# Hyperbolic graph layer followed by a sparse edge-message layer with dense fallback

A Trainium2 kernel in Tile, and a series of changes to it. Each change is traced through the code, then its result is given.

For each of 22 row blocks, `layer0` loads a slab of the adjacency, accumulates its product with `y` in PSUM on TensorE, and takes the slab's signs on ScalarE. `keys` and the generator `extract` turn those signs into edge tiles: a selection matrix `R`, neighbour indices `J` and gathered edge values `V`. `layer0_end` finishes the first layer for a chunk of blocks and stores destination features into the DRAM `table`; `fetch` gathers rows of `table` into a ring of seven `dd` buffers, and `messages` applies Gelu and sums per node. `node` and `finish` generators, advanced by `step`, do the update and two layer norms out of the `fin` pool. The scheduler derives the waits from the accesses of tiles and of `table`, and a flag computed at the end selects a dense recomputation if the edge lists overflowed.

## The inputs

The reference program's inputs, by name, type and shape:

~~~text
x: float32 [2708, 128]
adj: float32 [2708, 2708]
L0_gnn_W: float32 [128, 128]
L1_gnn_msg_w: float32 [128, 256]
L1_gnn_msg_b: float32 [128]
L1_gnn_upd_w: float32 [128, 256]
L1_gnn_upd_b: float32 [128]
L1_gnn_ln_w: float32 [128]
L1_gnn_ln_b: float32 [128]
~~~

## The kernel

This version passes the check below.

~~~python
from contextlib import ExitStack
import numpy as np
import concourse.bass as bass
import concourse.tile as tile
from concourse import mybir
from concourse.masks import make_identity
from concourse._compat import with_exitstack
F32 = mybir.dt.float32
U32 = mybir.dt.uint32
BF16 = mybir.dt.bfloat16
I32 = mybir.dt.int32
AF = mybir.ActivationFunctionType
OP = mybir.AluOpType
AX = mybir.AxisListType
P = 128
BALL_EPS = 1e-5
MIN_NORM = 1e-15
DEN_EPS = 1e-10
LN_EPS = 1e-5
MAGIC = 1597463007.0
FAR = 6.103033
BREAKS = (11, 18)
CHUNKS = [(0, 13), (13, 18), (18, 22)]
PARTS = (0, 1, 2, 2)
GROUPS = [(0, 8), (8, 6), (14, 4), (18, 2), (20, 2)]
EARLY = 8
FETCH = 14
SPLIT, BITS = 13, 16
RING = 7
def group_of(b):
    if b == 0:
        return [
            [(0, 1, 8), (1, 2, 8)],
            [(2, 4, 8), (4, 6, 4), (6, 8, 4)],
            [(8, 10, 4), (10, 13, 4), (13, 14, 4), (14, 16, 4)],
            [(16, 19, 4), (19, 22, 4)],
        ]
    if b == 1:
        return [[(0, 4, 4), (4, 8, 2), (8, 13, 2), (13, 22, 2)]]
    return [[(0, 4, 2 if b < 9 else 1), (4, 13, 1), (13, 22, 1)]]
TILES = [6, 6, 5, 3, 8, 7, 5, 5, 4, 4, 4, 4, 4, 3, 3, 4, 3, 3, 3, 3, 3, 3, 3, 2, 1]
LATE = [0, 0, 2, 3, 3, 3, 2, 2, 2, 2, 2, 2, 2, 1, 1, 2, 1, 1, 2, 2, 2, 2, 2, 1, 1]
SPAN = 8192.0
def lists():
    out, t, c = [], 0, 0
    for b in range(22):
        for groups in group_of(b):
            n, late = TILES[len(out)], LATE[len(out)]
            wa = 8 * sum(g[2] for g in groups if g[0] < SPLIT)
            wb = 8 * sum(g[2] for g in groups if g[0] >= SPLIT)
            wa, wb = wa + 8 * (wa > 0), wb + 8 * (wb > 0)
            out.append((b, groups, c, wa, wb, t, n, late))
            t += n
            c += wa + wb
    return out, t, c
@with_exitstack
def hyperbolic_then_message_kernel(
    ctx: ExitStack,
    tc: tile.TileContext,
    adj: bass.AP,
    adj_t: bass.AP,
    x_nm: bass.AP,
    x_t: bass.AP,
    pack: bass.AP,
    table: bass.AP,
    out: bass.AP,
):
    nc = tc.nc
    N, D = adj.shape[0], P
    assert N % 2 == 0
    NB = (N + P - 1) // P
    NP = NB * P
    rows = [min(P, N - b * P) for b in range(NB)]
    full = NB if rows[-1] == P else NB - 1
    LISTS, NT, NC = lists()
    CMAX = max(v[3] + v[4] for v in LISTS)
    NL = len(LISTS)
    TMAX = max(TILES)
    const = ctx.enter_context(tc.tile_pool(name="const", bufs=1))
    big = ctx.enter_context(tc.tile_pool(name="big", bufs=1))
    sc = ctx.enter_context(tc.tile_pool(name="sc", bufs=1))
    ps = ctx.enter_context(tc.tile_pool(name="ps", bufs=2, space=bass.MemoryType.PSUM))
    pk = const.tile([P, pack.shape[1]], F32, name="pk")
    nc.scalar.dma_start(pk, pack)
    w0_sb, wT, rowvec, o = pk[:, :D], pk[:, D : 5 * D].rearrange("p (i d) -> p i d", d=D), {}, 5 * D
    for name in ("ub", "lw", "lb", "mbr"):
        rowvec[name] = pk[:, o : o + D]
        o += D
    mb, dg = pk[:, o : o + 1], pk[:, o + 1 : o + 1 + NB]
    xT = big.tile([P, NP], F32, name="xT")
    x_sb = big.tile([P, NB, D], F32, name="x_sb")
    for q, (to, of) in enumerate(((xT, x_t), (x_sb.rearrange("p b d -> p (b d)"), x_nm))):
        for h in range(2):
            s = slice(h * NP // 2, (h + 1) * NP // 2)
            nc.sync.dma_start(to[:, s], of[:, s])
    ident = const.tile([P, P], F32, name="ident")
    make_identity(nc, ident)
    ones = const.tile([P, P], F32, name="ones")
    nc.gpsimd.memset(ones, 1.0)
    nhalf = const.tile([P, 1], F32, name="nhalf")
    nc.gpsimd.memset(nhalf, -0.5)
    ones_b = const.tile([P, P], BF16, name="ones_b")
    nc.gpsimd.memset(ones_b, 1.0)
    tri = const.tile([P, P], BF16, name="tri")
    nc.gpsimd.affine_select(
        tri, ones_b, pattern=[[1, P]], compare_op=OP.is_gt, fill=0.0, base=0, channel_multiplier=-1
    )
    loose = dict(allow_small_or_imprecise_dtypes=True)
    iota = const.tile([P, TMAX * P], F32, name="iota")
    nc.gpsimd.iota(iota, pattern=[[1, TMAX * P]], base=0, channel_multiplier=0, **loose)
    iotaN = const.tile([P, P], F32, name="iotaN")
    nc.gpsimd.tensor_scalar(iotaN, iota[:, :P], float(N), 1.0, op0=OP.mult, op1=OP.add)
    nc.gpsimd.tensor_scalar_add(iota, iota, 0.5)
    place = const.tile([P, TMAX], F32, name="place")
    nc.gpsimd.iota(place, pattern=[[P, TMAX]], base=1, channel_multiplier=1, **loose)
    nc.gpsimd.tensor_scalar(place, place, SPAN, float(BITS * P), op0=OP.mult, op1=OP.add)
    zs = []
    for i in range(2):
        z = const.tile([P, CMAX + 1], F32, name=f"z{i}")
        nc.gpsimd.iota(z[:, 0:1], pattern=[[0, 1]], base=0, channel_multiplier=1, **loose)
        nc.gpsimd.tensor_scalar(z[:, 0:1], z[:, 0:1], float(N), 1.0, op0=OP.mult, op1=OP.add)
        zs.append(z)
    key = const.tile([P, BITS], I32, name="key")
    nc.gpsimd.iota(key, pattern=[[-1, BITS]], base=127 + 23, channel_multiplier=0)
    nc.vector.tensor_scalar(key, key, 23, None, op0=OP.logical_shift_left)
    kd = const.tile([P, BITS, P], BF16, name="kd")
    nc.gpsimd.affine_select(
        kd,
        key.bitcast(F32).unsqueeze(2).to_broadcast([P, BITS, P]),
        pattern=[[0, BITS], [-1, P]],
        compare_op=OP.is_equal,
        fill=0.0,
        base=0,
        channel_multiplier=1,
    )
    mrow = const.tile([1, 4, P], BF16, name="mrow")
    nc.gpsimd.iota(mrow, pattern=[[0, 4], [-1, P]], base=P, channel_multiplier=0, **loose)
    R = big.tile([P, NT, P], F32, name="R")
    J = const.tile([P, NT], U32, name="J")
    V = const.tile([P, NT], F32, name="V")
    rid = const.tile([P, NT], F32, name="rid")
    top = const.tile([P, NC], F32, name="top")
    limit = const.tile([P, NT], F32, name="limit")
    nc.gpsimd.memset(limit, N - 1.0)
    for _, _, _, wa, wb, t0, n, late in LISTS:
        if n > late:
            nc.gpsimd.memset(limit[:, t0 : t0 + n - late], SPLIT * P - 1.0)
    deg = const.tile([P, NL, 3], F32, name="deg")
    nc.gpsimd.memset(deg, 0.0)
    oe = const.tile([P, NL, 2], F32, name="oe")
    signs = const.tile([P, NB], F32, name="signs")
    poss = const.tile([P, NL], F32, name="poss")
    cap = const.tile([P, NL], F32, name="cap")
    least = const.tile([P, NL], F32, name="least")
    for l, (_, _, _, wa, wb, _, n, late) in enumerate(LISTS):
        nc.gpsimd.memset(cap[:, l : l + 1], float(n * P))
        nc.gpsimd.memset(least[:, l : l + 1], float((n - late) * P if wa and wb else 0))
    of_block = {b: [l for l, v in enumerate(LISTS) if v[0] == b] for b in range(NB)}
    def gather(o, src, at):
        nc.gpsimd.indirect_dma_start(
            out=o, out_offset=None, in_=src, in_offset=bass.IndirectOffsetOnAxis(ap=at, axis=0)
        )
    mx = big.tile([P, NB, D], F32, name="mx")
    y = big.tile([P, NB, D + 2], F32, name="y")
    nom = big.tile([P, NB, D + 2], F32, name="nom")
    def bank(name, bufs=2):
        return ps.tile([P, 512], F32, name=name, bufs=bufs)
    def flat(t):
        return t.rearrange("p b d -> p (b d)")
    def wide(t, n):
        return t.unsqueeze(1).to_broadcast([P, n, D])
    count = [0]
    def cols(n):
        count[0] += 1
        return sc.tile([P, NB], F32, name=f"c{count[0]}")[:, :n]
    def rsqrt(v, n, pool=None, two=False):
        if two:
            h, t, o = (sc.tile([P, 2, NB], F32, name=f"two{k}")[:, :, :n] for k in range(3))
            h = h.bitcast(I32)
        elif pool is None:
            h, t, o = cols(n).bitcast(I32), cols(n), cols(n)
        else:
            h = pool.tile([P, n], I32, name="rh")
            t = pool.tile([P, n], F32, name="rt")
            o = pool.tile([P, n], F32, name="ro")
        nc.vector.tensor_scalar(h, v.bitcast(I32), 1, None, op0=OP.arith_shift_right)
        nc.vector.tensor_scalar(o.bitcast(I32), h, -1.0, MAGIC, op0=OP.mult, op1=OP.add)
        for _ in range(3):
            nc.vector.tensor_mul(t, o, o)
            nc.vector.scalar_tensor_tensor(t, t, -0.5, v, op0=OP.mult, op1=OP.mult)
            nc.vector.scalar_tensor_tensor(o, t, 1.5, o, op0=OP.add, op1=OP.mult)
        return o
    def root(ss, n):
        a, o = cols(n), cols(n)
        nc.vector.tensor_scalar_max(a, ss, MIN_NORM * MIN_NORM)
        q = rsqrt(a, n)
        nc.vector.tensor_mul(o, a, q)
        return o, q
    def artanh(v, n):
        z, zz, p, a, b = (cols(n) for _ in range(5))
        nc.vector.tensor_scalar_min(z, v, 1.0 - BALL_EPS)
        nc.vector.tensor_scalar(a, z, -1.0, 1.0, op0=OP.mult, op1=OP.add)
        nc.vector.reciprocal(a, a)
        nc.vector.scalar_tensor_tensor(b, z, 1.0, a, op0=OP.add, op1=OP.mult)
        nc.scalar.activation(b, b, AF.Ln)
        nc.vector.tensor_mul(zz, z, z)
        nc.vector.tensor_scalar_mul(p, zz, 1.0 / 15)
        for k in (13, 11, 9, 7, 5, 3):
            nc.vector.scalar_tensor_tensor(p, p, 1.0 / k, zz, op0=OP.add, op1=OP.mult)
        nc.vector.scalar_tensor_tensor(p, p, 1.0, z, op0=OP.add, op1=OP.mult)
        nc.vector.scalar_tensor_tensor(p, z, 0.25, p, op0=OP.is_lt, op1=OP.mult)
        nc.vector.scalar_tensor_tensor(a, z, 0.25, b, op0=OP.is_ge, op1=OP.mult)
        nc.vector.scalar_tensor_tensor(p, a, 0.5, p, op0=OP.mult, op1=OP.add)
        return p
    def touch(func, after):
        nc.scalar.activation(cols(1), after[:, 0:1], func)
    stream = ctx.enter_context(tc.tile_pool(name="stream", bufs=2))
    small = ctx.enter_context(tc.tile_pool(name="small", bufs=2))
    edge = ctx.enter_context(tc.tile_pool(name="edge", bufs=2))
    fin = ctx.enter_context(tc.tile_pool(name="fin", bufs=4))
    ss_x, ss_m = cols(NB), cols(NB)
    touch(AF.Ln, ones)
    quads = [(g, min(4, NB - g)) for g in range(0, NB, 4)]
    for g, n in quads:
        mp = bank("kx")
        for k in range(n):
            s = slice((g + k) * P, (g + k + 1) * P)
            nc.tensor.matmul(mp[:, k * P : (k + 1) * P], lhsT=xT[:, s], rhs=w0_sb, start=True, stop=True)
        setup = nc.scalar.copy(flat(mx[:, g : g + n, :]), mp[:, : n * P])
        t = small.tile([P, 4, D], F32, name="work", bufs=3)
        nc.vector.tensor_mul(t[:, :n, :], mx[:, g : g + n, :], mx[:, g : g + n, :])
        nc.vector.tensor_reduce(ss_m[:, g : g + n], t[:, :n, :], axis=AX.X, op=OP.add)
    for b in range(NB):
        t = small.tile([P, D], F32, name="junk")
        setup = nc.scalar.activation(t, x_sb[:, b, :], AF.Square, accum_out=ss_x[:, b : b + 1])
    xn, xq = root(ss_x, NB)
    ax = artanh(xn, NB)
    nc.vector.tensor_mul(ax, ax, xq)
    touch(AF.Tanh, ax)
    mxn, mxq = root(ss_m, NB)
    a, th, u, v, c = (cols(NB) for _ in range(5))
    nc.vector.tensor_mul(a, ax, mxn)
    nc.scalar.activation(u, a, AF.Exp, scale=-2.0)
    nc.scalar.activation(th, a, AF.Tanh)
    nc.vector.tensor_scalar_add(v, u, 1.0)
    nc.vector.reciprocal(v, v)
    nc.vector.tensor_mul(v, v, v)
    nc.vector.scalar_tensor_tensor(v, u, 4.0, v, op0=OP.mult, op1=OP.mult)
    nc.vector.tensor_scalar_max(v, v, BALL_EPS)
    nc.vector.reciprocal(v, v)
    nc.vector.tensor_mul(c, th, mxq)
    nc.vector.scalar_tensor_tensor(c, v, 2.0, c, op0=OP.mult, op1=OP.mult)
    nc.vector.memset(y[:, :, D + 1 : D + 2], 1.0)
    nc.vector.tensor_scalar(y[:, :, D], v, 2.0, -1.0, op0=OP.mult, op1=OP.add)
    for g, n in quads:
        nc.vector.tensor_mul(
            y[:, g : g + n, :D], mx[:, g : g + n, :], c[:, g : g + n].unsqueeze(2).to_broadcast([P, n, D])
        )
    both = sc.tile([P, 2, NB], F32, name="both")
    ss, sp = both[:, 0], both[:, 1]
    products = []
    def layer0(b):
        aT = stream.tile([P, NB, P], F32, name="aT")
        nc.sync.dma_start(aT, adj_t[b])
        sgn = stream.tile([P, NB, P], BF16, name="sgn")
        nc.scalar.activation(sgn, aT, AF.Sign, accum_out=signs[:, b : b + 1])
        op = bank("mp", 3)
        for j in range(NB):
            if j in BREAKS:
                yield
            p = nc.tensor.matmul(
                op[:, : D + 2], lhsT=aT[:, j, :], rhs=y[:, j, :], start=(j == 0), stop=(j == NB - 1)
            )
        products.append(p)
        nc.vector.scalar_tensor_tensor(
            nom[:, b, :], y[:, b, :], dg[:, b : b + 1], op[:, : D + 2], op0=OP.mult, op1=OP.add
        )
        v, t = nom[:, b, :D], small.tile([P, D], F32, name="junk")
        nc.scalar.activation(t, v, AF.Square, accum_out=ss[:, b : b + 1])
        t = small.tile([P, D], F32, name="junk_p", bufs=1)
        nc.vector.scalar_tensor_tensor(
            t, v, 0.0, v, op0=OP.max, op1=OP.mult, accum_out=sp[:, b : b + 1]
        )
        yield sgn
    def keys(l, sgn):
        b, groups, c0, wa, wb, *_ = LISTS[l]
        w = len(groups) * P
        kp = bank("kx")
        nc.tensor.matmul(
            kp[:, :w], lhsT=ones_b[0:1, :], rhs=mrow.rearrange("p g m -> p (g m)")[:, :w], start=True, stop=False
        )
        for i, (j0, j1, _) in enumerate(groups):
            for j in range(j0, j1):
                q = j if j0 < SPLIT else j - NB + BITS
                nc.tensor.matmul(
                    kp[:, i * P : (i + 1) * P], lhsT=sgn[:, j, :], rhs=kd[:, q, :], start=False,
                    stop=(i == len(groups) - 1 and j == j1 - 1),
                )
        c = c0 + 8 * (wa > 0)
        for i, (_, _, S) in enumerate(groups):
            seg = kp[:, i * P : (i + 1) * P].rearrange("p (m s) -> p s m", s=S)
            for s in range(S):
                nc.vector.max(top[:, c : c + 8], seg[:, s, :])
                c += 8
        t = small.tile([P, 4 * P], BF16, name="junk_s", bufs=1)
        nc.scalar.activation(t[:, :w], kp[:, :w], AF.Sign, accum_out=poss[:, l : l + 1])
    EXP = 0x7F800000
    def extract(l):
        b, groups, c0, wa, wb, t0, n, late = LISTS[l]
        C = wa + wb
        def tmp(name, dt=F32, w=CMAX):
            return small.tile([P, w], dt, name=name, bufs=2 if name in ("m", "whole") else 1)[:, :C]
        tk = top[:, c0 : c0 + C]
        u0, u1 = 8 * (wa > 0), C - 8 * (wb > 0)
        lead, rest = tmp("lead"), tmp("rest")
        nc.vector.tensor_scalar(
            lead.bitcast(I32)[:, u0:u1], tk.bitcast(I32)[:, u0:u1], EXP, None, op0=OP.bitwise_and
        )
        nc.vector.tensor_tensor(rest[:, u0:u1], tk[:, u0:u1], lead[:, u0:u1], op=OP.subtract)
        if wa:
            nc.vector.max(tk[:, 0:8], rest[:, 8:wa])
        if wb:
            nc.vector.max(tk[:, C - 8 : C], rest[:, wa : C - 8])
        m = tmp("m")
        parts = [(k, s) for k, s in ((0, slice(0, wa)), (1, slice(wa, C))) if s.stop > s.start]
        for k, s in parts:
            nc.vector.tensor_scalar(
                m[:, s], tk[:, s], 256.0, None, op0=OP.is_ge, op1=OP.add, accum_out=deg[:, l, k + 1 : k + 2]
            )
        whole = tmp("whole", I32)
        nc.scalar.copy(whole, tk)
        op = bank("sel", 1)
        db = small.tile([P, 3], BF16, name="db")
        nc.scalar.copy(db, deg[:, l, :])
        nc.tensor.matmul(op[:, 0:2], lhsT=tri, rhs=db[:, 1:3], start=True, stop=False)
        nc.tensor.matmul(op[:, 0:2], lhsT=ones_b, rhs=db[:, 0:2], start=False, stop=True)
        nc.scalar.copy(oe[:, l, :], op[:, 0:2])
        mid = small.tile([P, 2], F32, name="mid")
        nc.vector.scalar_tensor_tensor(mid, op[:, 0:2], -2.0, deg[:, l, 1:3], op0=OP.mult, op1=OP.subtract)
        for k, _ in parts:
            first = n - late if k and wa else 0
            dl = deg[:, l, k + 1 : k + 2]
            for k0 in range(first, n, 4):
                k1 = min(n, k0 + 4)
                r0 = small.tile([P, 4 * P], F32, name="work", bufs=3)[:, : (k1 - k0) * P]
                nc.scalar.activation(r0, iota[:, k0 * P : k1 * P], AF.Abs, scale=2.0, bias=mid[:, k : k + 1])
                o = flat(R[:, t0 + k0 : t0 + k1, :])
                if k and wa:
                    nc.vector.scalar_tensor_tensor(o, r0, dl, o, op0=OP.is_lt, op1=OP.add)
                else:
                    nc.vector.tensor_scalar(o, r0, dl, None, op0=OP.is_lt)
        yield
        scan, code = tmp("scan"), tmp("code")
        bits, low = tmp("bits", I32), tmp("low", I32)
        nc.vector.tensor_scalar(
            bits, tk.bitcast(I32), 16, 0x7F80, op0=OP.logical_shift_right, op1=OP.bitwise_and
        )
        nc.vector.tensor_scalar(low, whole, 255, None, op0=OP.bitwise_and)
        for k, s in parts:
            nc.vector.tensor_tensor_scan(scan[:, s], m[:, s], m[:, s], oe[:, l, k : k + 1], op0=OP.add, op1=OP.max)
            nc.vector.scalar_tensor_tensor(
                code[:, s], bits[:, s], 17281.0 + P * (NB - BITS) * k, low[:, s], op0=OP.subtract, op1=OP.add
            )
        z = zs[l % 2][:, : C + 1]
        nc.vector.scalar_tensor_tensor(z[:, 1:], scan, SPAN, code, op0=OP.mult, op1=OP.add)
        F = small.tile([P, TMAX], U32, name="F", bufs=3)
        step = 512 // (C + 1)
        for k0 in range(0, n, step):
            k1 = min(n, k0 + step)
            w = k1 - k0
            t = slice(t0 + k0, t0 + k1)
            sp = bank("sel", 1)[:, : w * (C + 1)].rearrange("p (t c) -> p t c", t=w)
            for k in range(w):
                nc.tensor.matmul(sp[:, k, :], lhsT=R[:, t0 + k0 + k, :], rhs=z, start=True, stop=True)
            dist = small.tile([P, 512], F32, name="work", bufs=3)[:, : w * C].rearrange("p (t c) -> p t c", t=w)
            nc.vector.tensor_tensor(
                dist, sp[:, :, 1:], place[:, k0:k1].unsqueeze(2).to_broadcast([P, w, C]), op=OP.subtract
            )
            nc.scalar.copy(rid[:, t], sp[:, :, 0])
            near = small.tile([P, TMAX], F32, name="near")[:, :w]
            nc.vector.tensor_reduce(near, dist, axis=AX.X, op=OP.min, apply_absolute_value=True)
            nc.vector.scalar_tensor_tensor(J[:, t], near, -1.0, limit[:, t], op0=OP.add, op1=OP.min)
            nc.vector.scalar_tensor_tensor(
                F[:, k0:k1], J[:, t], float(b * P * N - 1), rid[:, t], op0=OP.add, op1=OP.add
            )
        for t in range(t0, t0 + n):
            gather(V[:, t : t + 1], adj.rearrange("i (j o) -> (i j) o", o=1), F[:, t - t0 : t - t0 + 1])
    x1, x1T, gd = x_sb, xT, nom
    s_nm = mx
    def layer0_end(b0, b1):
        n = b1 - b0
        sb = slice(b0, b1)
        count[0] = 0
        touch(AF.Ln, ones)
        den, r = nom[:, sb, D], nom[:, sb, D + 1]
        di, sr, w, p, neg, e, f = (cols(n) for _ in range(7))
        nc.vector.scalar_tensor_tensor(di, den, -1.0, den, op0=OP.mult, op1=OP.max)
        nc.vector.tensor_scalar_max(di, di, DEN_EPS)
        nc.vector.reciprocal(di, di)
        nc.vector.tensor_scalar(sr, den, 0.0, 0.5, op0=OP.is_ge, op1=OP.subtract)
        nc.vector.tensor_mul(sr, sr, r)
        nc.vector.tensor_sub(w, ss[:, sb], sp[:, sb])
        nc.vector.scalar_tensor_tensor(p, sr, 0.0, sp[:, sb], op0=OP.is_ge, op1=OP.mult)
        nc.vector.tensor_scalar(neg, sr, 0.0, None, op0=OP.is_lt)
        nc.vector.scalar_tensor_tensor(w, w, 0.0, neg, op0=OP.max, op1=OP.mult)
        nc.vector.tensor_add(sp[:, sb], w, p)
        a = sc.tile([P, 2, NB], F32, name="norms")[:, :, :n]
        nc.vector.tensor_scalar_max(a, both[:, :, sb], MIN_NORM * MIN_NORM)
        q = rsqrt(a, n, two=True)
        nc.vector.tensor_mul(a, a, q)
        nc.vector.tensor_mul(f, a[:, 0], di)
        t = artanh(f, n)
        touch(AF.Gelu, t)
        nc.vector.tensor_mul(e, t, sr)
        nc.vector.tensor_scalar(e, e, FAR, -FAR, op0=OP.min, op1=OP.max)
        nc.vector.tensor_mul(e, e, q[:, 0])
        nc.vector.tensor_mul(w, e, a[:, 1])
        nc.scalar.activation(f, w, AF.Tanh)
        nc.vector.tensor_mul(f, f, q[:, 1])
        yield
        st, mv = sc.tile([P, n, 6], F32, name=f"st{b0}"), sc.tile([P, n, 2], F32, name=f"mv{b0}")
        parts = [(g, min(4, b1 - g)) for g in range(b0, b1, 4)]
        for g, gn in parts:
            tm = nom[:, g : g + gn, :D]
            for k in range(gn):
                nc.scalar.activation(nom[:, g + k, :D], nom[:, g + k, :D], AF.Relu, scale=f[:, g + k - b0 : g + k - b0 + 1])
            nc.vector.tensor_add(tm, tm, x_sb[:, g : g + gn, :])
            for k in range(gn):
                nc.vector.bn_stats(st[:, g + k - b0, :], nom[:, g + k, :D])
                nc.vector.bn_aggr(mv[:, g + k - b0, :], st[:, g + k - b0, :])
        ve = cols(n)
        nc.vector.tensor_scalar_add(ve, mv[:, :, 1], LN_EPS)
        rs = rsqrt(ve, n)
        yield
        for g, gn in parts:
            tp = bank("kx")
            for k in range(gn):
                i = g + k - b0
                nc.vector.tensor_scalar(
                    x1[:, g + k, :], nom[:, g + k, :D], mv[:, i, 0:1], rs[:, i : i + 1], op0=OP.subtract, op1=OP.mult
                )
                nc.tensor.transpose(tp[:, k * P : (k + 1) * P], x1[:, g + k, :], ident)
            nc.scalar.copy(x1T[:, g * P : (g + gn) * P], tp[:, : gn * P])
            dt = edge.tile([P, 4, D], F32, name="dt", bufs=1)
            for k0 in range(0, gn, 2):
                n2 = min(2, gn - k0)
                sd = bank("X")
                for k in range(n2):
                    i = slice((g + k0 + k) * P, (g + k0 + k + 1) * P)
                    nc.tensor.matmul(
                        sd[:, 2 * k * D : 2 * (k + 1) * D], lhsT=x1T[:, i], rhs=flat(wT[:, 0:2, :]), start=True, stop=True
                    )
                sd = sd.rearrange("p (b h d) -> p h b d", h=2, d=D)[:, :, :n2, :]
                nc.scalar.copy(dt[:, k0 : k0 + n2, :], sd[:, 1])
                i = slice(g + k0, g + k0 + n2)
                nc.vector.tensor_add(s_nm[:, i, :], sd[:, 0], wide(rowvec["mbr"], n2))
            nc.sync.dma_start(
                table[g * P : (g + gn) * P, :].rearrange("(b p) d -> p b d", p=P), dt[:, :gn, :]
            )
            nc.vector.tensor_add(gd[:, g : g + gn, :D], s_nm[:, g : g + gn, :], dt[:, :gn, :])
            yield
    xlb = y
    def moments(v, st, mv, ks, k0=0):
        for k in ks:
            nc.vector.bn_stats(st[:, k - k0, :], v[:, k, :])
            nc.vector.bn_aggr(mv[:, k, :], st[:, k - k0, :])
    def inverse_root(ve, n, pool, last):
        if not last:
            return rsqrt(ve, n, pool)
        o = pool.tile([P, n], F32, name="ro")
        nc.gpsimd.tensor_tensor(o, ve, nhalf[:, 0:1].to_broadcast([P, n]), op=OP.pow)
        return o
    def update(h, k, b, ags):
        up = bank("sel", 1)
        s = slice(b * P, (b + 1) * P)
        nc.tensor.matmul(up[:, :D], lhsT=x1T[:, s], rhs=wT[:, 2, :], start=True, stop=False)
        for ag in ags:
            nc.tensor.matmul(up[:, :D], lhsT=ag, rhs=wT[:, 3, :], start=False, stop=False)
        nc.tensor.matmul(up[:, :D], lhsT=ones[0:1, :], rhs=rowvec["ub"][0:1, :], start=False, stop=True)
        nc.scalar.activation(h[:, k, :], up[:, :D], AF.Gelu)
    def finish(h, b0, n, pool, last):
        mv = mvs.pop(b0)
        ve = pool.tile([P, n], F32, name="ve1")
        nc.vector.tensor_scalar_add(ve, mv[:, :, 1], LN_EPS)
        rs = inverse_root(ve, n, pool, last)
        yield
        st = pool.tile([P, n, 6], F32, name="st1")
        mw = pool.tile([P, n, 2], F32, name="mv1")
        for k in range(n):
            v = h[:, k, :]
            nc.vector.scalar_tensor_tensor(v, v, mv[:, k, 0:1], rowvec["lw"], op0=OP.subtract, op1=OP.mult)
            nc.vector.scalar_tensor_tensor(v, v, rs[:, k : k + 1], xlb[:, b0 + k, :D], op0=OP.mult, op1=OP.add)
            moments(h, st, mw, [k])
            if k % 2 and k + 1 < n:
                yield
        ve = pool.tile([P, n], F32, name="ve1")
        nc.vector.tensor_scalar_add(ve, mw[:, :, 1], LN_EPS)
        yield
        rs = inverse_root(ve, n, pool, last)
        if not last:
            nb = pool.tile([P, n], F32, name="nb")
            nc.vector.scalar_tensor_tensor(nb, mw[:, :, 0], -1.0, rs, op0=OP.mult, op1=OP.mult)
        for k in range(n):
            v, r = h[:, k, :], rows[b0 + k]
            if last:
                nc.vector.tensor_scalar(v, v, mw[:, k, 0:1], rs[:, k : k + 1], op0=OP.subtract, op1=OP.mult)
            else:
                nc.scalar.activation(v, v, AF.Identity, scale=rs[:, k : k + 1], bias=nb[:, k : k + 1])
            nc.sync.dma_start(out[(b0 + k) * P : (b0 + k) * P + r, :], h[:r, k, :])
        yield
    mvs = {}
    def first(h, b0, n, pool, k):
        if k == 0:
            mvs[b0] = pool.tile([P, n, 2], F32, name="mv0")
        st = pool.tile([P, 1, 6], F32, name="st0")
        nc.vector.tensor_add(h[:, k, :], h[:, k, :], x1[:, b0 + k, :])
        moments(h, st, mvs[b0], [k], k)
    def node(h, k, b, b0, n, more, pool=fin):
        agT = edge.tile([P, P], F32, name="agT")
        nc.scalar.copy(agT, sums.pop(b)[:, :P])
        yield
        update(h, k, b, [agT, *more])
        yield
        first(h, b0, n, pool, k)
        if k == n - 1:
            yield
            yield from finish(h, b0, n, pool, last=(b == NB - 1))
    queue = []
    def step():
        for g in list(queue):
            if next(g, queue) is queue:
                queue.remove(g)
    own_of = [0]
    def own(b, ag):
        while own_of[0] <= b:
            g = own_of[0]
            own_of[0] = g1 = min(NB, g + 4)
            nc.scalar.activation(gd[:, g:g1, :D], gd[:, g:g1, :D], AF.Gelu)
            for k in range(g, g1):
                nc.scalar.mul(gd[:, k, :D], gd[:, k, :D], dg[:, k : k + 1])
        nc.tensor.matmul(ag[:, :P], lhsT=gd[:, b, :D], rhs=ident, start=True, stop=False)
    early, late, soon = {}, {}, set()
    for b in range(NB):
        spans = [(t0, t0 + n - lt, t0 + n) for l in of_block[b] for *_, t0, n, lt in [LISTS[l]]]
        early[b] = [t for a, e, _ in spans for t in range(a, e)]
        late[b] = [t for _, e, z in spans for t in range(e, z)]
        soon.update(early[b])
    def fours(parts, before):
        v = [(b, t, t == ts[0], t == ts[-1], before) for b, ts in parts for t in ts]
        return [v[k : k + 4] for k in range(0, len(v), 4)]
    work = fours([(b, early[b]) for b in range(EARLY)], True)
    ahead = len(work)
    work += fours([(b, late[b] if b < EARLY else early[b] + late[b]) for b in range(NB)], False)
    rooms, sums, whole = [], {}, []
    done = [0]
    group = {b: (g0, gn) for g0, gn in GROUPS for b in range(g0, g0 + gn)}
    def fetch():
        if len(rooms) < (len(work) if whole else ahead):
            dd = edge.tile([P, 4, P], F32, name="dd", bufs=RING)
            for k, (_, t, *_) in enumerate(work[len(rooms)]):
                gather(dd[:, k, :], table[: SPLIT * P] if t in soon else table, J[:, t : t + 1])
            rooms.append(dd)
    def messages():
        q, ts = done[0], work[done[0]]
        done[0] += 1
        w = len(ts)
        dd = rooms[q][:, :w, :]
        X = bank("kx" if q >= ahead and q % 2 else "X").rearrange("p (t d) -> p t d", d=D)[:, :w, :]
        rv = edge.tile([P, 4, P], F32, name="rv", bufs=2)
        for k, (b, t, *_) in enumerate(ts):
            nc.tensor.matmul(X[:, k, :], lhsT=R[:, t, :], rhs=s_nm[:, b, :], start=True, stop=True)
            nc.vector.tensor_scalar(
                rv[:, k, :], iotaN, rid[:, t : t + 1], V[:, t : t + 1], op0=OP.is_equal, op1=OP.mult
            )
        nc.vector.tensor_tensor(dd, X, dd, op=OP.add)
        nc.scalar.activation(dd, dd, AF.Gelu)
        for k, (b, t, first, final, before) in enumerate(ts):
            mine = before or b >= EARLY
            if first:
                while len(sums) > 2:
                    step()
                sums[b] = bank("mp", 3)
                if mine:
                    own(b, sums[b])
            nc.tensor.matmul(
                sums[b][:, :P], lhsT=dd[:, k, :], rhs=rv[:, k, :], start=(first and not mine), stop=final
            )
            if final and before:
                nc.scalar.copy(gd[:, b, :D], sums.pop(b)[:, :P])
            elif final:
                g0, gn = group[b]
                queue.append(node(gd[:, g0 : g0 + gn, :D], b - g0, b, g0, gn, [gd[:, b, :D]] if b < EARLY else []))
        fetch()
        step()
    ends, found, placed = [], [], []
    def go_on(b, at):
        for b1, e in ends:
            for _ in range(PARTS[min(2 * (b - b1) + at, 3)]):
                next(e, None)
    with tc.issue_after(setup.ins):
        for b in range(NB):
            block = layer0(b)
            next(block)
            go_on(b, 0)
            for x in placed:
                next(x, None)
            placed = []
            next(block)
            go_on(b, 1)
            for x in found:
                next(x)
            placed, found = found, []
            sgn = next(block)
            for l in of_block[b]:
                keys(l, sgn)
                found.append(extract(l))
            if b == 0 or b == NB - 1:
                for x in found:
                    next(x)
                    next(x, None)
                for x in placed:
                    next(x, None)
                found, placed = [], []
            if b >= FETCH:
                fetch()
            for b0, b1 in CHUNKS:
                if b == b1 - 1 and b1 < NB:
                    ends.append((b1, layer0_end(b0, b1)))
                    next(ends[-1][1])
    for _, e in ends:
        for _ in e:
            pass
    for _ in layer0_end(*CHUNKS[-1]):
        with tc.issue_after(products[-1].ins):
            for _ in range(2):
                messages()
    whole.append(True)
    while len(rooms) < done[0] + RING:
        fetch()
    for g, n in quads:
        nc.vector.tensor_add(xlb[:, g : g + n, :D], x1[:, g : g + n, :], wide(rowvec["lb"], n))
    while done[0] < len(work):
        messages()
    while queue:
        step()
    bad = sc.tile([P, NL], F32, name="bad")
    nc.vector.tensor_add(bad, oe[:, :, 1], deg[:, :, 2])
    nc.vector.tensor_tensor(bad, bad, cap, op=OP.is_gt)
    low_ = sc.tile([P, NL], F32, name="low_")
    nc.vector.tensor_tensor(low_, oe[:, :, 1], least, op=OP.is_lt)
    nc.vector.tensor_add(bad, bad, low_)
    runs = []
    for _, _, c0, wa, wb, *_ in LISTS:
        if runs and runs[-1][2:4] == (wa, wb):
            runs[-1] = (*runs[-1][:4], runs[-1][4] + 1)
        else:
            runs.append((c0, 0, wa, wb, 1))
    seconds = [
        top[:, c0 : c0 + k * (wa + wb)].rearrange("p (k w) -> p k w", w=wa + wb)[:, :, s]
        for c0, _, wa, wb, k in runs
        for s in ([slice(0, 8)] if wa else []) + ([slice(wa + wb - 8, wa + wb)] if wb else [])
    ]
    bad1 = sc.tile([P, len(seconds) + 2], F32, name="bad1")
    for i, v in enumerate(seconds):
        k = v.shape[1]
        f = small.tile([P, NL, 8], F32, name="bits3")[:, :k, :]
        nc.vector.tensor_scalar(f.bitcast(I32), v.bitcast(I32), EXP, None, op0=OP.bitwise_and)
        nc.vector.tensor_tensor(f, v, f, op=OP.subtract)
        nc.vector.tensor_reduce(bad1[:, i : i + 1], f, axis=AX.XY, op=OP.max)
    nc.vector.tensor_reduce(
        bad1[:, -2:-1], top.rearrange("p (k e) -> p k e", e=8)[:, :, 7], axis=AX.X, op=OP.max
    )
    nc.vector.tensor_scalar(bad1[:, :-1], bad1[:, :-1], 256.0, None, op0=OP.is_ge)
    nc.vector.tensor_reduce(bad1[:, -1:], bad, axis=AX.X, op=OP.max)
    flags = sc.tile([P, 2], F32, name="flags")
    nc.vector.tensor_reduce(flags[:, 0:1], bad1, axis=AX.X, op=OP.max)
    nc.vector.tensor_reduce(flags[:, 1:2], poss, axis=AX.X, op=OP.add)
    nc.vector.tensor_scalar(
        flags[:, 1:2], flags[:, 1:2], float(P * sum(len(v[1]) for v in LISTS)), None, op0=OP.not_equal
    )
    cnt = sc.tile([P, 2], F32, name="cnt")
    nc.vector.tensor_reduce(cnt[:, 0:1], signs, axis=AX.X, op=OP.add)
    nc.vector.tensor_reduce(cnt[:, 1:2], deg.rearrange("p l k -> p (l k)"), axis=AX.X, op=OP.add)
    bp = bank("sel", 1)
    nc.tensor.matmul(bp[:, 0:2], lhsT=ones, rhs=flags, start=True, stop=True)
    nc.tensor.matmul(bp[:, 2:4], lhsT=ones, rhs=cnt, start=True, stop=True)
    tot = sc.tile([P, 4], F32, name="tot")
    nc.scalar.copy(tot, bp[:, 0:4])
    nc.vector.tensor_tensor(tot[:, 2:3], tot[:, 2:3], tot[:, 3:4], op=OP.not_equal)
    nc.vector.tensor_add(tot[:, 0:1], tot[:, 0:1], tot[:, 1:2])
    nc.vector.tensor_add(tot[:, 0:1], tot[:, 0:1], tot[:, 2:3])
    flag = sc.tile([P, 1], I32, name="flag")
    nc.vector.tensor_copy(flag, tot[:, 0:1])
    dense = nc.values_load(flag[0:1, 0:1], min_val=0, max_val=2 * P + 1)
    with tc.If(dense > 0):
        with tc.tile_pool(name="dn", bufs=1) as dn:
            room = R.rearrange("p t i -> p (t i)")
            dT, sT, agT, row = (room[:, k * NP : (k + 1) * NP] for k in range(4))
            ge = flat(mx)
            nc.vector.memset(agT, 0.0)
            for c0 in range(0, NP, 512):
                c1_ = min(NP, c0 + 512)
                dp = bank("mp", 3)
                nc.tensor.matmul(dp[:, : c1_ - c0], lhsT=wT[:, 1, :], rhs=x1T[:, c0:c1_], start=True, stop=True)
                nc.vector.tensor_copy(dT[:, c0:c1_], dp[:, : c1_ - c0])
                sp = bank("kx")
                nc.tensor.matmul(sp[:, : c1_ - c0], lhsT=wT[:, 0, :], rhs=x1T[:, c0:c1_], start=True, stop=True)
                nc.vector.tensor_scalar_add(sT[:, c0:c1_], sp[:, : c1_ - c0], mb)
            with tc.For_i(0, N, 1) as i:
                nc.sync.dma_start(row[:, :N], adj[bass.ds(i, 1), :].to_broadcast([P, N]))
                nc.scalar.activation(ge[:, :N], dT[:, :N], AF.Gelu, bias=sT[:, bass.ds(i, 1)])
                nc.vector.tensor_mul(ge[:, :N], ge[:, :N], row[:, :N])
                nc.vector.tensor_reduce(agT[:, bass.ds(i, 1)], ge[:, :N], axis=AX.X, op=OP.add)
            for b in range(NB):
                h = dn.tile([P, 1, D], F32, name="h")
                update(h, 0, b, [agT[:, b * P : (b + 1) * P]])
                first(h, b, 1, dn, 0)
                for _ in finish(h, b, 1, dn, last=False):
                    pass
_INS = [
    "x",
    "adj",
    "L0_gnn_W",
    "L1_gnn_msg_w",
    "L1_gnn_msg_b",
    "L1_gnn_upd_w",
    "L1_gnn_upd_b",
    "L1_gnn_ln_w",
    "L1_gnn_ln_b",
]
def by_partition(a, w):
    n = a.shape[0]
    nb = (n + P - 1) // P
    whole = np.zeros((nb * P, w), a.dtype)
    whole[:n] = a.reshape(n, w)
    return whole.reshape(nb, P, w).transpose(1, 0, 2).reshape(P, nb * w)
def layouts(x, adj, w0, msg_w, msg_b, upd_w, upd_b, ln_w, ln_b):
    n = adj.shape[0]
    nb = (n + P - 1) // P
    whole = np.zeros((nb * P, nb * P), adj.dtype)
    whole[:n, :n] = adj
    np.fill_diagonal(whole, 0.0)
    t = whole.reshape(nb, P, nb, P).transpose(0, 3, 2, 1)
    xt = np.zeros((P, nb * P), x.dtype)
    xt[:, :n] = x.T
    parts = [w0] + [w[:, h * P : (h + 1) * P].T for w in (msg_w, upd_w) for h in (0, 1)]
    parts += [np.broadcast_to(v, (P, P)) for v in (upd_b, ln_w, ln_b, msg_b)]
    parts += [msg_b.reshape(P, 1), by_partition(np.diagonal(adj), 1)]
    return {
        "adj_t": np.ascontiguousarray(t),
        "x_nm": by_partition(x, P),
        "x_t": xt,
        "pack": np.ascontiguousarray(np.concatenate(parts, axis=1)),
    }
def kernel(**inputs):
    import numpy as _np
    import concourse.bacc as _bacc
    import concourse.tile as _tile
    from concourse import mybir as _mybir
    from concourse.bass_utils import run_bass_kernel_spmd as _run
    nc = _bacc.Bacc("TRN2", target_bir_lowering=False, num_devices=1)
    arrays = {}
    def put(name, a):
        a = _np.ascontiguousarray(a)
        arrays[f"in_{name}_dram"] = a
        return nc.dram_tensor(f"in_{name}_dram", a.shape, _mybir.dt.from_np(a.dtype), kind="ExternalInput").ap()
    arrays_in = [_np.asarray(inputs[name]) for name in _INS]
    adj = put("adj", arrays_in[1])
    args = {name: put(name, a) for name, a in layouts(*arrays_in).items()}
    shape = arrays_in[0].shape
    table = nc.dram_tensor("table_dram", (-(-shape[0] // P) * P, P), F32, kind="Internal").ap()
    out = nc.dram_tensor("out_0_dram", shape, _mybir.dt.from_np(_np.dtype("float32")), kind="ExternalOutput").ap()
    with _tile.TileContext(nc) as tc:
        hyperbolic_then_message_kernel(
            tc,
            adj,
            *args.values(),
            table,
            out,
        )
    r = _run(nc, [arrays], core_ids=[0])
    return r.results[0]["out_0_dram"]
~~~

## The check

Each version is built for the chip and then run in the instruction-level simulator with its race detector on. The run must end, and the outputs must be finite and agree with the reference within bounds. A version can fail by a data race (a PSUM bank conflict among them), a semaphore race, a deadlock, NaN or inf, wrong values, a read of memory that it has not written, or a refusal by the build. The simulator fills memory that was never written with NaN and refuses most reads of bytes that still belong to an earlier tile. Tile gives a tile its slot at its first write; tiles of one tag take their slots in the order in which the code first writes them, while other ready work may be reordered; a deadlock over slots is found when the kernel is built.

## Change 1, to the kernel above

~~~diff
--- before.py
+++ after.py
@@ -21,7 +21,6 @@
 FAR = 6.103033
 BREAKS = (11, 18)
 CHUNKS = [(0, 13), (13, 18), (18, 22)]
-PARTS = (0, 1, 2, 2)
 GROUPS = [(0, 8), (8, 6), (14, 4), (18, 2), (20, 2)]
 EARLY = 8
 FETCH = 14
@@ -262,7 +261,7 @@
     def layer0(b):
         aT = stream.tile([P, NB, P], F32, name="aT")
         nc.sync.dma_start(aT, adj_t[b])
-        sgn = stream.tile([P, NB, P], BF16, name="sgn")
+        sgn = stream.tile([P, NB, P], BF16, name="sgn", bufs=1)
         nc.scalar.activation(sgn, aT, AF.Sign, accum_out=signs[:, b : b + 1])
         op = bank("mp", 3)
         for j in range(NB):
@@ -458,6 +457,9 @@
                 table[g * P : (g + gn) * P, :].rearrange("(b p) d -> p b d", p=P), dt[:, :gn, :]
             )
             nc.vector.tensor_add(gd[:, g : g + gn, :D], s_nm[:, g : g + gn, :], dt[:, :gn, :])
+            nc.scalar.activation(gd[:, g : g + gn, :D], gd[:, g : g + gn, :D], AF.Gelu)
+            for k in range(g, g + gn):
+                nc.scalar.mul(gd[:, k, :D], gd[:, k, :D], dg[:, k : k + 1])
             yield
     xlb = y
     def moments(v, st, mv, ks, k0=0):
@@ -530,14 +532,7 @@
         for g in list(queue):
             if next(g, queue) is queue:
                 queue.remove(g)
-    own_of = [0]
     def own(b, ag):
-        while own_of[0] <= b:
-            g = own_of[0]
-            own_of[0] = g1 = min(NB, g + 4)
-            nc.scalar.activation(gd[:, g:g1, :D], gd[:, g:g1, :D], AF.Gelu)
-            for k in range(g, g1):
-                nc.scalar.mul(gd[:, k, :D], gd[:, k, :D], dg[:, k : k + 1])
         nc.tensor.matmul(ag[:, :P], lhsT=gd[:, b, :D], rhs=ident, start=True, stop=False)
     early, late, soon = {}, {}, set()
     for b in range(NB):
@@ -566,7 +561,7 @@
         w = len(ts)
         dd = rooms[q][:, :w, :]
         X = bank("kx" if q >= ahead and q % 2 else "X").rearrange("p (t d) -> p t d", d=D)[:, :w, :]
-        rv = edge.tile([P, 4, P], F32, name="rv", bufs=2)
+        rv = edge.tile([P, 4, P], F32, name="rv", bufs=3)
         for k, (b, t, *_) in enumerate(ts):
             nc.tensor.matmul(X[:, k, :], lhsT=R[:, t, :], rhs=s_nm[:, b, :], start=True, stop=True)
             nc.vector.tensor_scalar(
@@ -593,20 +588,14 @@
         fetch()
         step()
     ends, found, placed = [], [], []
-    def go_on(b, at):
-        for b1, e in ends:
-            for _ in range(PARTS[min(2 * (b - b1) + at, 3)]):
-                next(e, None)
     with tc.issue_after(setup.ins):
         for b in range(NB):
             block = layer0(b)
             next(block)
-            go_on(b, 0)
             for x in placed:
                 next(x, None)
             placed = []
             next(block)
-            go_on(b, 1)
             for x in found:
                 next(x)
             placed, found = found, []
@@ -621,13 +610,16 @@
                 for x in placed:
                     next(x, None)
                 found, placed = [], []
+            for e in ends:
+                for _ in range(3):
+                    next(e, None)
             if b >= FETCH:
                 fetch()
             for b0, b1 in CHUNKS:
                 if b == b1 - 1 and b1 < NB:
-                    ends.append((b1, layer0_end(b0, b1)))
-                    next(ends[-1][1])
-    for _, e in ends:
+                    ends.append(layer0_end(b0, b1))
+                    next(ends[-1])
+    for e in ends:
         for _ in e:
             pass
     for _ in layer0_end(*CHUNKS[-1]):
~~~

The change gives `sgn` one buffer and `rv` three, moves the Gelu and `dg` scaling of `gd` from `own` into `layer0_end`, and advances each pending `layer0_end` three steps per block. Two things are to be checked: whether `keys` has issued every read of `sgn` before the next `layer0` writes it, and whether every `table[: SPLIT * P]` write is issued before the first `fetch`.

`layer0(b)` writes `sgn` with one ScalarE Sign instruction before its first `yield`. `keys` is a plain function, called for every list of the block in the same loop pass. Its matmuls with `lhsT=sgn[:, j, :]` make 22 reads per block, 2+6+8+6 over the four lists of block 0. The deferred `extract` reads `top`, never `sgn`. All 22 reads therefore precede the write of `layer0(b + 1)` in the code, and the `kp` banks they need are freed by `nc.vector.max` and Sign instructions that also come earlier, so one slot closes no circle.

`SPLIT` is 13, so early tiles index blocks 0 to 12. `layer0_end(0, 13)` takes its first step at `b` 12, and its parts start at 0, 4, 8 and 12. At `b` 13 three steps cover the statistics and parts 0 and 4; at `b` 14 they cover parts 8 and 12. That loop stands before `if b >= FETCH:` with `FETCH = 14`, so all four `table` writes are issued first and the gather waits for them. `own` is first called inside `messages`, after `ends` is drained, and the six calls of `messages` made during the last `layer0_end` reach only blocks 0 to 2, so it finds `gd` scaled.

Verdict: it passes the check.

Result: the version passed the check.

## Change 2, on top of change 1

~~~diff
--- before.py
+++ after.py
@@ -216,7 +216,7 @@
     stream = ctx.enter_context(tc.tile_pool(name="stream", bufs=2))
     small = ctx.enter_context(tc.tile_pool(name="small", bufs=2))
     edge = ctx.enter_context(tc.tile_pool(name="edge", bufs=2))
-    fin = ctx.enter_context(tc.tile_pool(name="fin", bufs=4))
+    fin = ctx.enter_context(tc.tile_pool(name="fin", bufs=2))
     ss_x, ss_m = cols(NB), cols(NB)
     touch(AF.Ln, ones)
     quads = [(g, min(4, NB - g)) for g in range(0, NB, 4)]
~~~

The change lowers the buffer count of the `fin` pool, which serves `first` and `finish`, from four to two. Two things are to be checked: whether a group's `mv0` can always get a slot while earlier groups in `queue` still hold theirs, and whether the `ro` tiles that `inverse_root` allocates for overlapping `finish` generators can be released without a circular wait.

After the last `messages()`, `queue` holds nodes 13, 17, 18, 19, 20 and 21. In the second pass of `while queue:`, node 20 asks for an `mv0` while groups 14 and 18 hold both slots. Group 14's last reads of its `mv0`, at `k` 2 and 3, use tiles already written and need no new slot, so they can be scheduled ahead. `mv0` only waits.

In the third pass node 17 writes its second `ve1` and yields; node 19 runs `k` 0 and 1, writes its second `ve1` and yields; node 21 enters `finish` and needs a third `ve1` from two slots. Node 17's `ve1` is freed by `rsqrt` in the fourth pass, whose Newton steps read `v` after writing `ro`. Tiles of tag `ro` are first written in code order, and node 21's `ro` comes before node 17's. Node 21 has `last` true, so its `ro` is written by the GpSimd `OP.pow`, which reads the `ve1` still without a slot. Node 19's second `ro` stands behind node 17's. Node 21's `ve1` thus waits on node 17's `ro`, which waits on node 21's `ro` and so on that same `ve1`: the circle is closed.

Verdict: it deadlocks.

Result: the version deadlocked.

~~~text
DeadlockException: Deadlock detected!
Tile ve1_5125 (needed by I-5126, InstTensorScalarPtr from kernel.py::486) is waiting for a slot of tag 've1' (without tag= or offset=, a tile's tag is its name) of pool 'fin' (bufs=2); all of that tag's slots are held by ve1_5111, ve1_5123.
If the tiles on a line above must be live at the same time, raise bufs= for their tag or give some of them another tag.
  line 765, in kernel: with _tile.TileContext(nc) as tc:
~~~

## Change 3, to the kernel above

~~~diff
--- before.py
+++ after.py
@@ -156,10 +156,13 @@
         nc.gpsimd.memset(cap[:, l : l + 1], float(n * P))
         nc.gpsimd.memset(least[:, l : l + 1], float((n - late) * P if wa and wb else 0))
     of_block = {b: [l for l, v in enumerate(LISTS) if v[0] == b] for b in range(NB)}
+    gap = const.tile([P, P], F32, name="gap")
     def gather(o, src, at):
-        nc.gpsimd.indirect_dma_start(
+        last = nc.gpsimd.indirect_dma_start(
             out=o, out_offset=None, in_=src, in_offset=bass.IndirectOffsetOnAxis(ap=at, axis=0)
         )
+        with tc.issue_after(last.ins), tc.high_priority():
+            nc.gpsimd.tensor_add(gap, ones, ones)
     mx = big.tile([P, NB, D], F32, name="mx")
     y = big.tile([P, NB, D + 2], F32, name="y")
     nom = big.tile([P, NB, D + 2], F32, name="nom")
@@ -363,7 +366,7 @@
             )
         z = zs[l % 2][:, : C + 1]
         nc.vector.scalar_tensor_tensor(z[:, 1:], scan, SPAN, code, op0=OP.mult, op1=OP.add)
-        F = small.tile([P, TMAX], U32, name="F", bufs=3)
+        F = small.tile([P, TMAX], U32, name="F", bufs=12)
         step = 512 // (C + 1)
         for k0 in range(0, n, step):
             k1 = min(n, k0 + step)
@@ -712,7 +715,7 @@
                 nc.vector.tensor_mul(ge[:, :N], ge[:, :N], row[:, :N])
                 nc.vector.tensor_reduce(agT[:, bass.ds(i, 1)], ge[:, :N], axis=AX.X, op=OP.add)
             for b in range(NB):
-                h = dn.tile([P, 1, D], F32, name="h")
+                h = room[:, 4 * NP : 4 * NP + D].unsqueeze(1)
                 update(h, 0, b, [agT[:, b * P : (b + 1) * P]])
                 first(h, b, 1, dn, 0)
                 for _ in finish(h, b, 1, dn, last=False):
~~~

The change follows each `gather` with a high-priority GpSimd add into a new `gap` tile, gives `F` twelve buffers, and places the dense path's `h` in `room`. Two things are to be checked: whether `room[:, 4 * NP : 4 * NP + D]` lies inside `R` and clear of other live data, and whether the `gap` adds can be scheduled among the gathers without a circular wait.

`TILES` sums to 99, so `room` has 99 × 128 = 12672 columns. `NP` is 2816; `dT`, `sT`, `agT` and `row` fill columns 0 to 11263, and `h` takes 11264 to 11391. It lies inside `R` and touches none of the four. The matmuls that read `R` as edge tiles come earlier in the code, and the accesses of `h` are tracked as those of any tile: the Gelu in `update` writes it before `first` reads it, and the next block's write follows the output DMA's read.

`gap` is one tile that nothing reads, so no add waits for a released slot. Each add depends on the memset of `ones`, on the add before it and, through `tc.issue_after(last.ins)`, on its own gather standing ahead of it on GpSimd. No gather reads `gap`, so every edge points back to earlier code, and priority only chooses among ready instructions. Repeated writes are safe: `gap` is a tile, and the scheduler derives the waits between the adds from their accesses of it. Twelve `F` slots only remove waits. No circle exists.

Verdict: it passes the check.

Result: the version passed the check.

## Change 4, on top of change 1

~~~diff
--- before.py
+++ after.py
@@ -20,25 +20,24 @@
 MAGIC = 1597463007.0
 FAR = 6.103033
 BREAKS = (11, 18)
-CHUNKS = [(0, 13), (13, 18), (18, 22)]
+CHUNKS = [(0, 10), (10, 17), (17, 22)]
 GROUPS = [(0, 8), (8, 6), (14, 4), (18, 2), (20, 2)]
 EARLY = 8
 FETCH = 14
-SPLIT, BITS = 13, 16
+SPLIT, BITS = 10, 16
 RING = 7
 def group_of(b):
     if b == 0:
         return [
             [(0, 1, 8), (1, 2, 8)],
             [(2, 4, 8), (4, 6, 4), (6, 8, 4)],
-            [(8, 10, 4), (10, 13, 4), (13, 14, 4), (14, 16, 4)],
+            [(8, 10, 4), (10, 12, 4), (12, 14, 4), (14, 16, 4)],
             [(16, 19, 4), (19, 22, 4)],
         ]
-    if b == 1:
-        return [[(0, 4, 4), (4, 8, 2), (8, 13, 2), (13, 22, 2)]]
-    return [[(0, 4, 2 if b < 9 else 1), (4, 13, 1), (13, 22, 1)]]
+    s = [4, 2, 2, 1] if b == 1 else [2, 1, 1, 1] if b < 9 else [1] * 4
+    return [[(0, 4, s[0]), (4, 10, s[1]), (10, 16, s[2]), (16, 22, s[3])]]
 TILES = [6, 6, 5, 3, 8, 7, 5, 5, 4, 4, 4, 4, 4, 3, 3, 4, 3, 3, 3, 3, 3, 3, 3, 2, 1]
-LATE = [0, 0, 2, 3, 3, 3, 2, 2, 2, 2, 2, 2, 2, 1, 1, 2, 1, 1, 2, 2, 2, 2, 2, 1, 1]
+LATE = [0, 0, 4, 3, 3, 3, 2, 2, 2, 2, 2, 2, 2, 1, 2, 2, 2, 2, 2, 2, 2, 2, 2, 1, 1]
 SPAN = 8192.0
 def lists():
     out, t, c = [], 0, 0
@@ -172,11 +171,8 @@
     def cols(n):
         count[0] += 1
         return sc.tile([P, NB], F32, name=f"c{count[0]}")[:, :n]
-    def rsqrt(v, n, pool=None, two=False):
-        if two:
-            h, t, o = (sc.tile([P, 2, NB], F32, name=f"two{k}")[:, :, :n] for k in range(3))
-            h = h.bitcast(I32)
-        elif pool is None:
+    def rsqrt(v, n, pool=None):
+        if pool is None:
             h, t, o = cols(n).bitcast(I32), cols(n), cols(n)
         else:
             h = pool.tile([P, n], I32, name="rh")
@@ -216,7 +212,7 @@
     stream = ctx.enter_context(tc.tile_pool(name="stream", bufs=2))
     small = ctx.enter_context(tc.tile_pool(name="small", bufs=2))
     edge = ctx.enter_context(tc.tile_pool(name="edge", bufs=2))
-    fin = ctx.enter_context(tc.tile_pool(name="fin", bufs=4))
+    fin = ctx.enter_context(tc.tile_pool(name="fin", bufs=2))
     ss_x, ss_m = cols(NB), cols(NB)
     touch(AF.Ln, ones)
     quads = [(g, min(4, NB - g)) for g in range(0, NB, 4)]
@@ -255,8 +251,7 @@
         nc.vector.tensor_mul(
             y[:, g : g + n, :D], mx[:, g : g + n, :], c[:, g : g + n].unsqueeze(2).to_broadcast([P, n, D])
         )
-    both = sc.tile([P, 2, NB], F32, name="both")
-    ss, sp = both[:, 0], both[:, 1]
+    ss, ssp = (sc.tile([P, NB], F32, name=name) for name in ("ss", "ssp"))
     products = []
     def layer0(b):
         aT = stream.tile([P, NB, P], F32, name="aT")
@@ -278,7 +273,7 @@
         nc.scalar.activation(t, v, AF.Square, accum_out=ss[:, b : b + 1])
         t = small.tile([P, D], F32, name="junk_p", bufs=1)
         nc.vector.scalar_tensor_tensor(
-            t, v, 0.0, v, op0=OP.max, op1=OP.mult, accum_out=sp[:, b : b + 1]
+            t, v, 0.0, v, op0=OP.max, op1=OP.mult, accum_out=ssp[:, b : b + 1]
         )
         yield sgn
     def keys(l, sgn):
@@ -392,30 +387,34 @@
         count[0] = 0
         touch(AF.Ln, ones)
         den, r = nom[:, sb, D], nom[:, sb, D + 1]
-        di, sr, w, p, neg, e, f = (cols(n) for _ in range(7))
-        nc.vector.scalar_tensor_tensor(di, den, -1.0, den, op0=OP.mult, op1=OP.max)
-        nc.vector.tensor_scalar_max(di, di, DEN_EPS)
+        di, t, v, e, f = (cols(n) for _ in range(5))
+        nc.vector.tensor_scalar_max(di, den, DEN_EPS)
+        nc.vector.tensor_scalar_min(t, den, -DEN_EPS)
+        nc.vector.scalar_tensor_tensor(di, den, 0.0, di, op0=OP.is_ge, op1=OP.mult)
+        nc.vector.scalar_tensor_tensor(t, den, 0.0, t, op0=OP.is_lt, op1=OP.mult)
+        nc.vector.tensor_add(di, di, t)
         nc.vector.reciprocal(di, di)
-        nc.vector.tensor_scalar(sr, den, 0.0, 0.5, op0=OP.is_ge, op1=OP.subtract)
-        nc.vector.tensor_mul(sr, sr, r)
-        nc.vector.tensor_sub(w, ss[:, sb], sp[:, sb])
-        nc.vector.scalar_tensor_tensor(p, sr, 0.0, sp[:, sb], op0=OP.is_ge, op1=OP.mult)
-        nc.vector.tensor_scalar(neg, sr, 0.0, None, op0=OP.is_lt)
-        nc.vector.scalar_tensor_tensor(w, w, 0.0, neg, op0=OP.max, op1=OP.mult)
-        nc.vector.tensor_add(sp[:, sb], w, p)
-        a = sc.tile([P, 2, NB], F32, name="norms")[:, :, :n]
-        nc.vector.tensor_scalar_max(a, both[:, :, sb], MIN_NORM * MIN_NORM)
-        q = rsqrt(a, n, two=True)
-        nc.vector.tensor_mul(a, a, q)
-        nc.vector.tensor_mul(f, a[:, 0], di)
-        t = artanh(f, n)
-        touch(AF.Gelu, t)
-        nc.vector.tensor_mul(e, t, sr)
+        nc.vector.tensor_mul(v, di, di)
+        nc.vector.tensor_mul(v, v, ss[:, sb])
+        tn, tq = root(v, n)
+        a = artanh(tn, n)
+        touch(AF.Gelu, a)
+        nc.vector.scalar_tensor_tensor(e, a, 0.5, r, op0=OP.mult, op1=OP.mult)
         nc.vector.tensor_scalar(e, e, FAR, -FAR, op0=OP.min, op1=OP.max)
-        nc.vector.tensor_mul(e, e, q[:, 0])
-        nc.vector.tensor_mul(w, e, a[:, 1])
-        nc.scalar.activation(f, w, AF.Tanh)
-        nc.vector.tensor_mul(f, f, q[:, 1])
+        nc.vector.tensor_mul(e, e, tq)
+        nc.vector.tensor_mul(e, e, di)
+        w, p = cols(n), cols(n)
+        nc.vector.tensor_sub(w, ss[:, sb], ssp[:, sb])
+        nc.vector.scalar_tensor_tensor(p, e, 0.0, ssp[:, sb], op0=OP.is_ge, op1=OP.mult)
+        nc.vector.tensor_scalar(t, e, 0.0, None, op0=OP.is_lt)
+        nc.vector.scalar_tensor_tensor(w, w, 0.0, t, op0=OP.max, op1=OP.mult)
+        nc.vector.tensor_add(w, w, p)
+        nc.vector.tensor_mul(t, e, e)
+        nc.vector.tensor_mul(w, w, t)
+        un, uq = root(w, n)
+        nc.scalar.activation(f, un, AF.Tanh)
+        nc.vector.tensor_mul(f, f, uq)
+        nc.vector.tensor_mul(f, f, e)
         yield
         st, mv = sc.tile([P, n, 6], F32, name=f"st{b0}"), sc.tile([P, n, 2], F32, name=f"mv{b0}")
         parts = [(g, min(4, b1 - g)) for g in range(b0, b1, 4)]
@@ -611,8 +610,8 @@
                     next(x, None)
                 found, placed = [], []
             for e in ends:
-                for _ in range(3):
-                    next(e, None)
+                next(e, None)
+                next(e, None)
             if b >= FETCH:
                 fetch()
             for b0, b1 in CHUNKS:
~~~

The change moves `SPLIT` to 10 with new `CHUNKS`, groups and `LATE`, halves the `fin` buffers, rewrites the scaling in `layer0_end`, and takes two steps per block. Two things are to be checked: whether `f` keeps its sign and magnitude for either sign of `den`, and whether every `table` row that early tiles can index is written before the first `fetch`.

The two masked terms make `di` the signed `den`, with magnitude at least `DEN_EPS`, before the reciprocal. `v` is `di`² × `ss`, so `tn` is the unsigned norm. `e` is artanh × 0.5`r`, clamped symmetrically, then times `tq` and `di`: |`di`| cancels and the sign of `den` remains. `w` selects the positive or negative squares by the sign of `e`, and `f` = tanh(`un`) × `uq` × `e` restores sign and magnitude, as tanh is odd.

No group straddles block 10, and `q = j if j0 < SPLIT else j - NB + BITS` maps blocks 10 to 21 to 4 to 15, inside `BITS`. `limit` holds early indices to 1279, blocks 0 to 9. `layer0_end(0, 10)` starts at `b` 9; two steps per block issue part 0 at `b` 10 and parts 4 and 8 at `b` 11, before the first `fetch` at `b` 14.

The halved `fin` also holds. Block 0 now leaves 7 late tiles, so 65 remain after the early ones. Node 17's second `rsqrt` then precedes node 19's second `ve1` and node 21's first, so each `ve1` request finds the reader of the `ve1` two before it already issued. Group 20's `mv0` waits only for group 14's reads at `k` 2 and 3, which need no slot.

Verdict: it passes the check.

Result: the version passed the check.
